# Threshold masks of the codebook quantizer: element type, scaling of the comparison, and mask buffering

A Trainium2 kernel in Tile, reviewed for correctness before it was run.

## The reference

~~~python
import numpy as np
import jax
import jax.numpy as jnp
def _softmax(x, axis=-1):
    return jax.nn.softmax(x, axis=axis)
def _gelu(x):
    return jax.nn.gelu(x, approximate=True)
def _silu(x):
    return jax.nn.silu(x)
def _sigmoid(x):
    return jax.nn.sigmoid(x)
def _layernorm(x, axis=-1, eps=1e-05):
    m = jnp.mean(x, axis=axis, keepdims=True)
    v = jnp.var(x, axis=axis, keepdims=True)
    return (x - m) / jnp.sqrt(v + eps)
def _scatter_add(tgt, idx, src, axis=0):
    return tgt.at[idx].add(src)
def _segment_sum(src, seg, n):
    return jax.ops.segment_sum(src, seg, n)
kernel_name = 'mk_adaln_ffn_d1_seqx_r2_033c92'
def setup_inputs(seed: int=0):
    np.random.seed(seed)
    _w = jnp.asarray
    def _rec_inputs():
        import jax
        import jax.numpy as jnp
        _rk = jax.random.key(seed)
        x = -0.000125 + 0.9999 * jax.random.normal(jax.random.fold_in(_rk, 1), (32, 128, 2048), jnp.float32)
        _lenS = 128 - jax.random.randint(jax.random.fold_in(_rk, 7), (32,), 0, max(1, 128 // 4) + 1, jnp.int32)
        _lenS2 = 128 - jax.random.randint(jax.random.fold_in(_rk, 8), (32,), 0, max(1, 128 // 4) + 1, jnp.int32)
        condB_codebook = -0.0625 + 0.715345 * jax.random.normal(jax.random.fold_in(_rk, 11), (32,), jnp.float32)
        return (x, condB_codebook)
    x, condB_codebook = _rec_inputs()
    def _L0_cond_setup():
        import jax, jax.numpy as jnp
        import numpy as np
        GROUP = 128
        LORA_ALPHA = 32.0
        LORA_RANK = 64
        key = jax.random.key(seed)
        k1, k2, k3, k4 = jax.random.split(key, 4)
        O, I = (2048, 2048)
        x = jax.random.normal(k1, (4, 1024, I), dtype=jnp.float32)
        weight = jax.random.normal(k2, (O, I), dtype=jnp.float32) * 0.02
        wg = weight.reshape(O, I // GROUP, GROUP)
        scale_log = jnp.log(jnp.clip(jnp.max(jnp.abs(wg), axis=2, keepdims=True), 1e-05))
        codebook = jnp.array([-1.0, -0.25, 0.0, 1.0], dtype=jnp.float32)
        lora_A = jax.random.normal(k3, (LORA_RANK, I), dtype=jnp.float32) * 0.02
        lora_B = jax.random.normal(k4, (O, LORA_RANK), dtype=jnp.float32) * 0.02
        return {'x': x, 'weight': weight, 'scale_log': scale_log, 'codebook': codebook, 'lora_A': lora_A, 'lora_B': lora_B}
    _L0_cond_all = _L0_cond_setup()
    _L0_cond_in = {k: v for k, v in _L0_cond_all.items() if k in ('weight', 'scale_log', 'lora_A', 'lora_B')}
    del _L0_cond_all
    def _L0_ffn_setup():
        import jax, jax.numpy as jnp
        import numpy as np
        B, S, D, O, R, E = (4, 1024, 2048, 2048, 16, 8)
        SCALING = 32.0 / 16.0
        key = jax.random.key(seed)
        ks = jax.random.split(key, 7)
        x = jax.random.normal(ks[0], (B, S, D), dtype=jnp.float32)
        W_base = jax.random.normal(ks[1], (O, D), dtype=jnp.float32) * 0.02
        b_base = jnp.zeros((O,), dtype=jnp.float32)
        A_w = jax.random.normal(ks[2], (R, D), dtype=jnp.float32) * 0.02
        B_w = jax.random.normal(ks[3], (O, R), dtype=jnp.float32) * 0.02
        router_w = jax.random.normal(ks[4], (E, D), dtype=jnp.float32) * 0.02
        cores = jax.random.normal(ks[5], (E, R, R), dtype=jnp.float32)
        return {'x': x, 'W_base': W_base, 'b_base': b_base, 'A_w': A_w, 'B_w': B_w, 'router_w': router_w, 'cores': cores}
    _L0_ffn_all = _L0_ffn_setup()
    _L0_ffn_in = {k: v for k, v in _L0_ffn_all.items() if k in ('W_base', 'b_base', 'A_w', 'B_w', 'router_w', 'cores')}
    del _L0_ffn_all
    return {'x': x, 'condB_codebook': condB_codebook, 'L0_cond_weight': _L0_cond_in['weight'], 'L0_cond_scale_log': _L0_cond_in['scale_log'], 'L0_cond_lora_A': _L0_cond_in['lora_A'], 'L0_cond_lora_B': _L0_cond_in['lora_B'], 'L0_ffn_W_base': _L0_ffn_in['W_base'], 'L0_ffn_b_base': _L0_ffn_in['b_base'], 'L0_ffn_A_w': _L0_ffn_in['A_w'], 'L0_ffn_B_w': _L0_ffn_in['B_w'], 'L0_ffn_router_w': _L0_ffn_in['router_w'], 'L0_ffn_cores': _L0_ffn_in['cores']}
def reference(x, condB_codebook, L0_cond_weight, L0_cond_scale_log, L0_cond_lora_A, L0_cond_lora_B, L0_ffn_W_base, L0_ffn_b_base, L0_ffn_A_w, L0_ffn_B_w, L0_ffn_router_w, L0_ffn_cores):
    import jax
    import jax.numpy as jnp
    def _L0_cond_ref(x, weight, scale_log, codebook, lora_A, lora_B):
        import jax, jax.numpy as jnp
        import numpy as np
        GROUP = 128
        LORA_ALPHA = 32.0
        LORA_RANK = 64
        O, I = weight.shape
        lora_delta = lora_B @ lora_A * (LORA_ALPHA / LORA_RANK)
        cb = codebook / jnp.clip(jnp.max(jnp.abs(codebook)), 1e-08)
        scale = jnp.exp(scale_log)
        wg = (weight + lora_delta).reshape(O, I // GROUP, GROUP)
        normalized = wg / scale
        thresholds = (cb[:-1] + cb[1:]) * 0.5
        idx = jnp.searchsorted(thresholds, normalized, side='left')
        quantized = cb[idx]
        w = jax.lax.stop_gradient(quantized - normalized) + normalized
        w_q = (w * scale).reshape(O, I)
        w_eff = w_q + lora_delta
        return x @ w_eff.T
    def _L0_ffn_ref(x, W_base, b_base, A_w, B_w, router_w, cores):
        import jax, jax.numpy as jnp
        import numpy as np
        B, S, D, O, R, E = (4, 1024, 2048, 2048, 16, 8)
        SCALING = 32.0 / 16.0
        result = jnp.einsum('bsd,od->bso', x, W_base) + b_base
        ax = jnp.einsum('bsd,rd->bsr', x, A_w)
        probs = jax.nn.softmax(jnp.einsum('bsd,ed->bse', x, router_w), axis=-1)
        per_expert = jnp.einsum('bsr,erq->bseq', ax, cores)
        mixed = jnp.einsum('bseq,bse->bsq', per_expert, probs)
        result = result + jnp.einsum('bsr,or->bso', mixed, B_w) * SCALING
        return result
    x = x + _L0_ffn_ref(_L0_cond_ref(x, L0_cond_weight, L0_cond_scale_log, condB_codebook, L0_cond_lora_A, L0_cond_lora_B), L0_ffn_W_base, L0_ffn_b_base, L0_ffn_A_w, L0_ffn_B_w, L0_ffn_router_w, L0_ffn_cores)
    return x
_drawn_inputs = setup_inputs
def setup_inputs(seed=0):
    import zlib
    import numpy as np
    out = dict(_drawn_inputs(seed))
    spreads = {'L0_ffn_b_base': (0.0, 0.1)}
    factors = {}
    for name, (base, spread) in spreads.items():
        noise = np.random.default_rng([zlib.crc32(name.encode()), seed]).standard_normal(out[name].shape)
        drawn = base * np.exp(spread * noise) if base else spread * noise
        out[name] = jnp.asarray(drawn.astype(out[name].dtype))
    for name, factor in factors.items():
        out[name] = (out[name] * factor).astype(out[name].dtype)
    return out
~~~

## The kernel before

This version passed the check below.

Parts that the change does not touch are left out, as marked.

~~~python
from contextlib import ExitStack
from itertools import chain
import concourse.bass as bass
import concourse.tile as tile
from concourse import mybir
from concourse.bass import ts
from concourse.masks import make_identity
from concourse._compat import with_exitstack
F32 = mybir.dt.float32
BF16 = mybir.dt.bfloat16
U16 = mybir.dt.uint16
U32 = mybir.dt.uint32
I32 = mybir.dt.int32
AF = mybir.ActivationFunctionType
ALU = mybir.AluOpType
AX = mybir.AxisListType
PSUM = bass.MemoryType.PSUM
DRAM = bass.MemoryType.DRAM
P = 128
BIG = 3.0e38
LORA_SCALE = 32.0 / 64.0
MIX_SCALE = 32.0 / 16.0
def quantizer_tables(nc, work, const, psum, cb, index, beside):
    K = cb.shape[1]
    levels = K.bit_length() - 1
    assert K == 1 << levels == 32
    v = nc.vector
    def new(name, n=K):
        return work.tile([P, n], F32, name=name)
    column = new("column")
    v.transpose(column, index)
    column = column[:, 0:1]
    before = new("before")
    v.tensor_scalar(before, index, column, None, ALU.is_lt)
    t = new("t")
    v.memset(t, BIG)
    lo, hi = new("lo"), new("hi")
    v.memset(lo, -BIG)
    v.memset(hi, BIG)
    def leaves():
        for d in range(levels):
            n, k = 1 << d, K >> (d + 1)
            node = t[:, k - 1 : k + (n - 1) * 2 * k : 2 * k].unsqueeze(2).to_broadcast([P, n, k])
            low = lo.rearrange("p (n c) -> p n c", n=n)[:, :, k : 2 * k]
            high = hi.rearrange("p (n c) -> p n c", n=n)[:, :, 0:k]
            yield v.tensor_tensor(low, low, node, ALU.max)
            yield v.tensor_tensor(high, high, node, ALU.min)
    beside = chain(beside, leaves())
    top, rtop = new("top", 1), new("rtop", 1)
    v.tensor_reduce(top, cb, AX.X, ALU.max, apply_absolute_value=True)
    next(beside, None)
    v.tensor_scalar(top, top, 1e-8, None, ALU.max)
    next(beside, None)
    v.reciprocal(rtop, top)
    next(beside, None)
    v.tensor_scalar(cb, cb, rtop, None, ALU.mult)
    next(beside, None)
    v.tensor_tensor(t[:, 0 : K - 1], cb[:, 0 : K - 1], cb[:, 1:K], ALU.add)
    next(beside, None)
    v.tensor_scalar(t[:, 0 : K - 1], t[:, 0 : K - 1], 0.5, None, ALU.mult)
    next(beside, None)
    own = new("own")
    v.transpose(own, t)
    next(beside, None)
    own = own[:, 0:1]
    same, rank = new("same"), new("rank")
    v.scalar_tensor_tensor(same, t, own, before, ALU.is_equal, ALU.mult)
    next(beside, None)
    v.scalar_tensor_tensor(same, t, own, same, ALU.is_lt, ALU.add)
    next(beside, None)
    some = new("some", 1)
    def row(out, total):
        wide = new(f"wide_{out.name}")
        v.tensor_copy(wide, total.to_broadcast([P, K]))
        next(beside, None)
        v.transpose(out, wide)
        next(beside, None)
    v.tensor_reduce(some, same, AX.X, ALU.add)
    next(beside, None)
    row(rank, some)
    v.scalar_tensor_tensor(same, rank, column, t, ALU.is_equal, ALU.mult)
    next(beside, None)
    mine = new("mine", 1)
    v.tensor_reduce(mine, same, AX.X, ALU.add)
    next(beside, None)
    neg_t = const.tile([P, K], F32, name="neg_t")
    minus = new("minus", 1)
    v.tensor_scalar(minus, mine, -1.0, 0.0, ALU.mult, ALU.add)
    next(beside, None)
    row(neg_t, minus)
    for _ in beside:
        pass
    v.scalar_tensor_tensor(lo, lo, mine, cb, ALU.is_le, ALU.mult)
    next(beside, None)
    v.scalar_tensor_tensor(lo, hi, mine, lo, ALU.is_gt, ALU.mult)
    next(beside, None)
    value = new("value", 1)
    v.tensor_reduce(value, lo, AX.X, ALU.add)
    next(beside, None)
    step = psum.tile([P, K], F32, name="step")
    row(step, value)
    base = const.tile([P, 5], F32, name="base")
    v.tensor_tensor(base[:, 0:1], step[:, 0:1], cb[:, 0:1], ALU.subtract)
    next(beside, None)
    v.tensor_copy(base[:, 2:3], step[:, 0:1])
    next(beside, None)
    v.tensor_tensor(base[:, 1:2], step[:, 1:2], base[:, 2:3], ALU.subtract)
    next(beside, None)
    v.tensor_copy(base[:, 3:4], step[:, 1:2])
    next(beside, None)
    v.tensor_tensor(base[:, 3:4], step[:, 2:3], base[:, 3:4], ALU.subtract)
    next(beside, None)
    v.tensor_scalar(base[:, 2:5:2], neg_t[:, 1:3], -1.0, None, ALU.mult)
    next(beside, None)
    return neg_t, step, base
def exp_exact(nc, v, work, out, x, n):
    shape = list(x.shape)
    k, r, y, spare = (work.tile(shape, F32, name=f"exp_{a}{n}") for a in ("k", "r", "y", "spare"))
    bits = work.tile(shape, I32, name=f"exp_bits{n}")
    half = 1.5 * 2.0**23
    def fused(out, in0, scalar, in1, op0, op1):
        if v is nc.vector:
            v.scalar_tensor_tensor(out, in0, scalar, in1, op0, op1)
        else:
            v.tensor_scalar(spare, in0, scalar, None, op0)
            v.tensor_tensor(out, spare, in1, op1)
    yield v.tensor_scalar(x, x, -87.0, 88.0, ALU.max, ALU.min)
    yield v.tensor_scalar(k, x, 1.44269504088896341, half, ALU.mult, ALU.add)
    yield v.tensor_scalar(k, k, half, None, ALU.subtract)
    yield fused(r, k, -0.693359375, x, ALU.mult, ALU.add)
    yield fused(r, k, 2.12194440e-4, r, ALU.mult, ALU.add)
    yield v.tensor_scalar(y, r, 1.9875691500e-4, None, ALU.mult)
    for c in (1.3981999507e-3, 8.3334519073e-3, 4.1665795894e-2, 1.6666665459e-1, 5.0000001201e-1):
        yield fused(y, y, c, r, ALU.add, ALU.mult)
    yield v.tensor_tensor(y, y, r, ALU.mult)
    yield v.tensor_tensor(y, y, r, ALU.add)
    yield v.tensor_scalar(bits, k, 127.0, float(1 << 23), ALU.add, ALU.mult)
    yield fused(out, y, 1.0, bits.bitcast(F32), ALU.add, ALU.mult)
@with_exitstack
def adaln_ffn_kernel(
    ctx: ExitStack,
    tc: tile.TileContext,
    xT: bass.AP,
    codebook: bass.AP,
    weight: bass.AP,
    scale_log: bass.AP,
    lora_A: bass.AP,
    lora_B: bass.AP,
    lora_BT: bass.AP,
    wbT: bass.AP,
    bias: bass.AP,
    raT: bass.AP,
    bwT: bass.AP,
    cores: bass.AP,
    outT: bass.AP,
):
    nc = tc.nc
    D, N = xT.shape
    NS, _, NM, _ = weight.shape
    NB = wbT.shape[0]
    OQ = wbT.shape[3]
    O = NB * OQ
    BC = OQ // 4
    NOB = O // P
    NI = D // P
    R = lora_A.shape[0]
    NRA = raT.shape[2]
    Q = bwT.shape[0]
    E = NRA - Q
    K = codebook.shape[0]
    T = K - 1
    F = NM * P
    RP = 32
    TG = 1024
    HT = TG // 2
    QT = TG // 4
    NG = N // TG
    NSUB = TG // P
    OUTER = [1, 5, 6, 2, 3, 7, 4]
    INNER = [1, 6, 5, 2, 7, 3, 4]
    slot = {m: i for i, m in enumerate(OUTER)}
    place = {m: i for i, m in enumerate((1, 2, 4, 5, 6, 3, 7))}
    NK = NS // 4
    HB = NK * 2
    strip = [j * NK + k for k in range(NK) for j in range(4)]
    const = ctx.enter_context(tc.tile_pool(name="const", bufs=1))
    dram = ctx.enter_context(tc.tile_pool(name="dram", bufs=1, space=DRAM))
    rac = const.tile([P, NS, RP], F32, name="rac")
    nc.gpsimd.memset(rac, 0.0)
    cb = const.tile([P, K], F32, name="cb")
    ident = const.tile([P, P], F32, name="ident")
    ones = const.tile([P, 1], F32, name="ones")
    accs = [const.tile([P, HT], F32, name=f"accs_{h}") for h in range(2)]
    cores_sb = const.tile([P, 4, RP], F32, name="cores_sb")
    bw_sb = const.tile([P, NOB // 4, P], F32, name="bw_sb")
    def constants():
# ... lines 197 to 201 left out
        for j in range(4):
            nc.sync.dma_start(cores_sb[:, j, 0:Q], cores)
            for rows, what in ((slice(RP * j, RP * j + Q), bwT), (slice(RP * j + Q, RP * j + Q + 1), bias)):
                nc.sync.dma_start(
                    bw_sb[rows].rearrange("q (f n) p -> q f n p", n=2),
                    what.rearrange("q (f j n p) -> q j f n p", j=4, n=2, p=P)[:, j],
                )
    wc_dram = [
        [dram.tile([P, 4, 4, BC], F32, name=f"wc_dram{g}{b}") for b in range(NB)] for g in range(NK)
    ]
    s_dram = dram.tile([7, 7, P, NK, OQ], F32, name="s_dram")
    UP = {1: 0, 2: 1, 7: 2, 4: 3}
    MORE = {5: 0, 6: 1, 3: 2}
    PAIRS = [(1, 2), (7, 4), (5, 6), (3,)]
# ... lines 216 to 242 left out
    def some(g, b, ms):
        which, at = ("up", UP) if ms[0] in UP else ("more", MORE)
        return cols[g, b][which][:, at[ms[0]] : at[ms[0]] + len(ms)]
    def inner_some(v, g, b, ms, z):
        z = z.rearrange("p (o m c) -> p o m c", m=4, c=BC)
# ... lines 248 to 250 left out
    def put(g, b, ms, q=nc.sync):
        c = ts(b, BC)
        y, z = some(g, b, ms), cols[g, b][ms]
        step = slot[ms[-1]] - slot[ms[0]] or 1
        to = s_dram[slot[ms[0]] : slot[ms[-1]] + 1 : step].rearrange("k m p g o -> p k m g o")
        for n in range(len(ms)):
            q.dma_start(to[:, n, 1:3, g, c], y[:, n, 1])
# ... lines 258 to 266 left out
    with ExitStack() as sa:
        sa.enter_context(tc.manual_schedule())
        lap = sa.enter_context(tc.tile_pool(name="lap", bufs=4))
        cl = sa.enter_context(tc.tile_pool(name="cl", bufs=1))
        xsp = sa.enter_context(tc.tile_pool(name="xsp", bufs=4))
        spool = sa.enter_context(tc.tile_pool(name="spool", bufs=2))
        wcp = sa.enter_context(tc.tile_pool(name="wcp", bufs=3))
        big1 = sa.enter_context(tc.tile_pool(name="big1", bufs=1))
        apool = sa.enter_context(tc.tile_pool(name="apool", bufs=3))
        ca = sa.enter_context(tc.tile_pool(name="ca", bufs=1))
        wpool = sa.enter_context(tc.tile_pool(name="wpool", bufs=2))
        zp = sa.enter_context(tc.tile_pool(name="zp", bufs=2))
        psum_t = sa.enter_context(tc.tile_pool(name="psum_t", bufs=1, space=PSUM))
        psum_d = sa.enter_context(tc.tile_pool(name="psum_d", bufs=1, space=PSUM))
        psum_m = sa.enter_context(tc.tile_pool(name="psum_m", bufs=3, space=PSUM))
        psum_a = sa.enter_context(tc.tile_pool(name="psum_a", bufs=2, space=PSUM))
        acc = [psum_a.tile([P, HT], F32, tag="acc", name=f"acc_{h}") for h in range(2)]
        scale = ca.tile([P, NS, NM], F32, name="scale")
        rscale = ca.tile([P, NS, NM], F32, name="rscale")
        lora_BT_sb = ca.tile([2 * R, 2, 4, P], F32, name="lora_BT_sb")
        strips = {}
        def load_w(i, n=1):
            w = wpool.tile([P, NM, P], F32, tag="w", name=f"w_{i}")
            for h in range(n):
                m = ts(h, NM // n)
                nc.sync.dma_start(w[:, m], weight[strip[i]][:, m])
            strips.setdefault(i, {})["w"] = w
        def load_la(i, q=nc.sync):
            la = lap.tile([2 * R, P], F32, tag="la", name=f"la_{i}")
            for h in range(2):
                q.dma_start(la[h * R : h * R + R], lora_A[:, ts(strip[i], P)])
            strips.setdefault(i, {})["la"] = la
        def delta(i, f):
            d = psum_d.tile([P, NM // 2, P], F32, tag="d", name=f"d_{i}_{f}")
            for n in range(4):
                for h in range(2):
                    rows = slice(h * R, h * R + R)
                    nc.tensor.matmul(
                        d[:, 4 * h + n, :], lora_BT_sb[rows, f, n, :], strips[i]["la"][rows],
                        start=True, stop=True,
                    )
            strips[i]["d"] = d
        def half(i, f, t):
            return strips[i][t][:, ts(f, NM // 2), :]
        def new_a(i):
            strips[i]["a"] = apool.tile([P, NM, P], F32, tag="a", name=f"a_{i}")
        def lora_part(i, f):
            w = half(i, f, "w")
            nc.vector.scalar_tensor_tensor(w, strips[i]["d"], LORA_SCALE, w, ALU.mult, ALU.add)
        def rescaled(i, f, v=nc.vector):
            w = half(i, f, "w")
            r = rscale[:, strip[i], ts(f, NM // 2)]
            v.tensor_tensor(w, w, r.unsqueeze(2).to_broadcast([P, NM // 2, P]), ALU.mult)
        mpool = sa.enter_context(tc.tile_pool(name="mpool", bufs=2))
        mpool0 = sa.enter_context(tc.tile_pool(name="mpool0", bufs=1))
        with tc.tile_pool(name="tables", bufs=1) as tables:
            index = tables.tile([P, K], F32, name="index")
            nc.vector.memset(index[:, 0:1], 0.0)
            for d in range(K.bit_length() - 1):
                nc.vector.tensor_scalar(index[:, 1 << d : 2 << d], index[:, 0 : 1 << d], float(1 << d), None, ALU.add)
            log = tables.tile([P, NS * NM], F32, name="log")
            nc.scalar.dma_start(log, scale_log.rearrange("p s m -> p (s m)"))
            nc.sync.dma_start(cb, codebook.partition_broadcast(P))
            for h in range(2):
                nc.sync.dma_start(
                    lora_BT_sb[h * R : h * R + R], lora_BT.rearrange("r (f h n p) -> r h f n p", h=2, n=4, p=P)[:, h]
                )
            load_la(0, nc.scalar)
            load_w(0, 2)
            new_a(0)
            load_w(1)
            for i in range(1, 3):
                load_la(i)
            flat, rflat = (a.rearrange("p s m -> p (s m)") for a in (scale, rscale))
            first_scales = exp_exact(nc, nc.vector, tables, flat[:, 0:NM], log[:, 0:NM], 0)
            neg_t, step, base = quantizer_tables(nc, tables, const, psum_t, cb, index, first_scales)
            nc.vector.reciprocal(rflat[:, 0:NM], flat[:, 0:NM])
            nc.scalar.copy(strips[0]["a"].rearrange("p m i -> p (m i)"), cb[:, 0:1].to_broadcast([P, F]))
            for _ in exp_exact(nc, nc.gpsimd, tables, flat[:, NM:], log[:, NM:], 1):
                pass
            for f in range(2):
                delta(0, f)
                lora_part(0, f)
                rescaled(0, f)
        ypool = sa.enter_context(tc.tile_pool(name="ypool", bufs=1))
        big0 = sa.enter_context(tc.tile_pool(name="big0", bufs=1))
        lora_B_sb = zp.tile([P, NM, R], F32, tag="z", name="lora_B_sb")
        nc.sync.dma_start(lora_B_sb, lora_B.rearrange("(m p) r -> p m r", p=P))
        NST = NB // 2
        wb = []
        for b in range(NST):
            t = (big0, big1)[b].tile([P, NM, OQ], F32, tag="wb", name=f"wb_{b}")
            for h in range(2):
                m = ts(h, NM // 2)
                nc.sync.dma_start(t[:, m, :], wbT[b][:, m, :])
            wb.append(t)
        ra_sb = cl.tile([P, NM, NRA], F32, name="ra_sb")
        nc.sync.dma_start(ra_sb, raT)
        NC = 4
        CM = NM // NC
        stream = [(b, c) for b in range(NST, NB) for c in range(NC)] * (NS + 1)
        pieces = []
        def load_piece(q=nc.sync):
            if len(pieces) < len(stream):
                b, c = stream[len(pieces)]
                t = wcp.tile([P, CM, OQ], F32, tag="wbp", name=f"wbp_{len(pieces)}")
                q.dma_start(t, wbT[b][:, ts(c, CM), :])
                pieces.append(t)
        for _ in range(3):
            load_piece()
        taken = iter(range(len(stream)))
        def scaled(i, f):
            if f == 0:
                new_a(i)
            nc.scalar.mul(half(i, f, "a"), strips[i]["d"], LORA_SCALE)
        def normalize(i, f):
            w = half(i, f, "w")
            nc.gpsimd.tensor_tensor(w, w, half(i, f, "a"), ALU.add)
            rescaled(i, f, nc.gpsimd)
        def level_0(i, f, part):
            q, a = half(i, f, "w"), half(i, f, "a")
            if part == 0:
                strips[i]["sg"] = mpool0.tile([P, NM // 2, P], BF16, tag="sg", name=f"sg_{i}_{f}")
                nc.scalar.activation(strips[i]["sg"], q, AF.Relu, bias=neg_t[:, 0:1])
            sg = strips[i]["sg"]
            if part == 1:
                nc.scalar.activation(sg, sg, AF.Sign)
            if part == 2:
                nc.scalar.activation(a, sg, AF.Identity, bias=cb[:, 0:1], scale=base[:, 0:1])
        def more_levels(i, f):
            a = half(i, f, "a")
            lv = mpool0.tile([P, NM // 2, P], F32, tag="lv", name=f"lv_{i}_{f}")
            v = nc.gpsimd
            for c in (1, 3):
                v.tensor_scalar(lv, half(i, f, "w"), base[:, c + 1 : c + 2], base[:, c : c + 1], ALU.is_gt, ALU.mult)
                v.tensor_tensor(a, a, lv, ALU.add)
        def new_mask(i, r):
            return mpool.tile([P, F], BF16, tag="above", name=f"above_{i}_{r}")
        def raise_to(i, r, above, f, n):
            c = ts(f, F // n)
            q = strips[i]["w"].rearrange("p m i -> p (m i)")[:, c]
            a = strips[i]["a"].rearrange("p m i -> p (m i)")[:, c]
            nc.scalar.activation(above[:, c], q, AF.Relu, bias=neg_t[:, r : r + 1])
            nc.vector.copy_predicated(
                a, above[:, c].bitcast(U16), step[:, r : r + 1].to_broadcast([P, F // n])
            )
        def quantize(i, at):
            for r in range(3 if i else 2, T):
                raise_to(i, r, new_mask(i, r), 0, 1)
                for do in at.get(r - 3, []):
                    do()
        def straight_through(i):
            last = i == NS - 1
            n = 4 if last else 2
            for h in range(n):
                m = ts(h, NM // n)
                w, a = strips[i]["w"][:, m, :], strips[i]["a"][:, m, :]
                sc = scale[:, strip[i], m].unsqueeze(2).to_broadcast([P, NM // n, P])
                v = nc.vector if last else nc.gpsimd
                v.tensor_tensor(a, a, w, ALU.subtract)
                v.tensor_tensor(a, a, w, ALU.add)
                v.tensor_tensor(a, a, sc, ALU.mult)
        lora_c = cl.tile([2 * R, NB // 2, OQ], F32, name="lora_c")
        lora_r = cl.tile([R, NRA], F32, name="lora_r")
        def lora_columns(pair):
            ps = psum_m.tile([P, OQ], F32, tag="m", name=f"lc_{pair}")
            for c in range(NC):
                t = [wb[pair][:, ts(c, CM), :], pieces[next(taken)]]
                for m in range(CM):
                    for h in range(2):
                        nc.tensor.matmul(
                            ps[h * R : h * R + R],
                            lora_B_sb[:, CM * c + m, :],
                            t[h][:, m, :],
                            start=c == 0 and m == 0,
                            stop=c == NC - 1 and m == CM - 1,
                            tile_position=(0, h * R),
                            skip_group_check=True,
                        )
                load_piece()
            nc.scalar.mul(lora_c[:, pair, :], ps, LORA_SCALE)
        def lora_router():
            ps = psum_m.tile([P, OQ], F32, tag="m", name="lc_r")
# ... lines 450 to 454 left out
        def low_rank(i, bs):
            for b in bs:
                rows = slice(b // NST * R, b // NST * R + R)
                nc.tensor.matmul(
                    strips[i][b], strips[i]["la"][rows], lora_c[rows, b % NST, :],
                    start=False, stop=True,
                )
        def multiply(i, b, c):
            if c == 0:
                strips[i][b] = psum_m.tile([P, OQ], F32, tag="m", name=f"m_{i}_{b}")
            ps = strips[i][b]
            t = wb[b][:, ts(c, CM), :] if b < NST else pieces[next(taken)]
            for m in range(CM):
                nc.tensor.matmul(
                    ps, strips[i]["a"][:, CM * c + m, :], t[:, m, :], start=c == 0 and m == 0, stop=False
                )
            if c == 0 and b == strip[i] % 4:
                nc.tensor.matmul(ps[:, ts(strip[i] // 4, BC)], ident, ident, start=False, stop=False)
            if b >= NST:
                load_piece(nc.scalar if i == NS - 1 else nc.sync)
        def multiply_router(i):
            ps = psum_m.tile([P, OQ], F32, tag="m", name=f"m_{i}_r")
            for m in range(NM):
                nc.tensor.matmul(
                    ps[:, :NRA], strips[i]["a"][:, m, :], ra_sb[:, m, :], start=(m == 0), stop=False
                )
            nc.tensor.matmul(ps[:, :NRA], strips[i]["la"][:R], lora_r, start=False, stop=True)
            strips[i]["r"] = ps
        def keep(i, b):
            out = spool.tile([P, 4, BC], F32, tag="out", name=f"out_{i}_{b}")
            nc.scalar.copy(out.rearrange("p q c -> p (q c)"), strips[i][b])
            (nc.scalar if i == NS - 1 else nc.sync).dma_start(wc_dram[i // 4][b][:, i % 4], out)
        def keep_router(i):
            nc.scalar.copy(rac[:, strip[i], 0:NRA], strips[i]["r"][:, :NRA])
        def load_route(i):
            strips[i]["x"] = []
            for n in range(4):
                x = xsp.tile([P, 2 * HT], F32, tag="xs", name=f"xs_{i}_{n}")
                nc.sync.dma_start(x, xT[ts(strip[i], P), ts(n, 2 * HT)])
                strips[i]["x"].append(x)
        def route(i):
            for n in range(8):
                j = n % 4
                nc.tensor.matmul(
                    acc[n // 4][RP * j : RP * j + RP],
                    rac[:, strip[i], :],
                    strips[i]["x"][n // 2][:, ts(n % 2, HT)],
                    start=i == 0,
                    stop=i == NS - 1,
# ... lines 504 to 507 left out
        def first_fetch(h):
            g = NK - 1
            t = ypool.tile([P, 2048], F32, tag="up", name=f"first_{h}")
            z = ypool.tile([P, 1536], F32, tag="more", name=f"first_z_{h}")
# ... lines 512 to 522 left out
        def first_put(h):
            y, z = first[h]
            y = y.rearrange("p b a k c -> p b a (k c)")
            c = ts(h, 2 * BC)
            to = s_dram[slot[1]].rearrange("m p g o -> p m g o")
            nc.gpsimd.dma_start(to[:, 0, NK - 1, c], y[:, 0, 0])
            nc.gpsimd.dma_start(to[:, 1:3, NK - 1, c], y[:, 1])
            nc.gpsimd.dma_start(to[:, 3:7, NK - 1, c], z[:, 0])
        def late_columns():
            t = big0.tile([P, NM, OQ], F32, tag="wb", name="late").rearrange("p m o -> p (m o)")
            for n, b in enumerate((0, 2)):
                f = t[:, 3584 * n : 3584 * n + 3584]
                columns(NK - 1, b, f[:, 0:2048], f[:, 2048:3584])
                fetch(NK - 1, b, range(3))
            for b in (0, 2):
                fetch(NK - 1, b, (3,))
            for b in (0, 2):
                if b == 0:
                    z = ypool.tile([P, 2048], F32, tag="up", name="late_z0")
                    z = (z[:, 0:1024], z[:, 1024:2048], t[:, 7168:8192])
                else:
                    more = ypool.tile([P, 1536], F32, tag="more", name="late_z1")
                    z = ypool.tile([P, 2048], F32, tag="up", name="late_z2")
                    z = (more[:, 0:1024], z[:, 0:1024], z[:, 1024:2048])
                last_outer(b)
                last_inner(b, (5, 6), z[0])
                last_inner(b, (2, 7), z[1])
                last_inner(b, (3,), z[2][:, 0:512])
                last_inner(b, (4,), z[2][:, 512:1024])
                last_put(b, (5, 6), (2, 7), (3,), (4,))
        made = {5: [(0, 0)], 6: [(0, 1)], 7: [(0, 2)], 8: [(0, 3)], 9: [(1, 0)], 10: [(1, 1)],
                11: [(1, 2)], 12: [(1, 3)], 13: [(2, 0)], 14: [(2, 1)], 15: [(2, 2), (2, 3)]}
        def products(i, bs, c):
            for b in bs:
                multiply(i, b, c)
            if c == NC - 1:
                low_rank(i, bs)
        masks = mpool.tile([P, F], BF16, tag="above", name="above_0_1")
        for f in range(2):
            c = ts(f, F // 2)
            q = strips[0]["w"].rearrange("p m i -> p (m i)")[:, c]
            a = strips[0]["a"].rearrange("p m i -> p (m i)")[:, c]
            above = mpool.tile([P, F // 2], F32, tag="above", name=f"above_0_0{f}")
            nc.scalar.activation(above, q, AF.Relu, bias=neg_t[:, 0:1])
            nc.vector.copy_predicated(a, above.bitcast(U32), step[:, 0:1].to_broadcast([P, F // 2]))
            raise_to(0, 1, masks, f, 2)
        constants()
        for i in range(NS):
            at = {}
            def behind(r, f, *args):
                at.setdefault(r, []).append(lambda: f(*args))
            if i > 1:
                products(i - 2, (3, 1), NC - 1)
                route(i - 2)
                behind(5, keep, i - 2, 3)
                behind(6, keep, i - 2, 1)
            if i + 1 < NS:
                delta(i + 1, 0)
                if i > 0:
                    behind(3, load_w, i + 1)
                behind(7, scaled, i + 1, 0)
                behind(8, normalize, i + 1, 0)
                for f, (a, b, c) in enumerate(((10, 12, 14), (16, 18, 20))):
                    behind(a, level_0, i + 1, f, 0)
                    behind(b, level_0, i + 1, f, 1)
                    behind(c, level_0, i + 1, f, 2)
                    behind(c, more_levels, i + 1, f)
                behind(11, scaled, i + 1, 1)
                behind(11, normalize, i + 1, 1)
            if i > 0:
                behind(9, load_route, i - 1)
                for c in range(2):
                    behind(2 + 3 * c, products, i - 1, (2, 0), c)
                if i + 1 < NS:
                    behind(7, delta, i + 1, 1)
                for c in range(2, NC):
                    behind(2 + 3 * c, products, i - 1, (2, 0), c)
                behind(13, multiply_router, i - 1)
                behind(17, keep, i - 1, 2)
                behind(19, keep, i - 1, 0)
                for c in range(NC - 1):
# ... lines 604 to 613 left out
            for n, (g, b) in enumerate(made.get(i, [])):
# ... lines 615 to 617 left out
                def begin(g, b):
                    columns(
                        g, b,
                        ypool.tile([P, 2048], F32, tag="up", name=f"up_{g}_{b}"),
                        ypool.tile([P, 1536], F32, tag="more", name=f"more_{g}_{b}"),
                    )
                    fetch(g, b)
                def inner_pair(g, b, ms):
                    z = zp.tile([P, 1024], F32, tag="z", name=f"z_{g}_{b}_{ms[0]}")
# ... lines 627 to 661 left out
        for h in range(2):
            nc.scalar.copy(accs[h], acc[h])
    ctx.enter_context(tc.manual_schedule())
    def pool(name, bufs=1, **kwargs):
        return ctx.enter_context(tc.tile_pool(name=name, bufs=bufs, reuse_waits="tile", **kwargs))
# ... lines 667 to 683 left out
    def load_x(tag, g, ih, th):
        x = (xpA if tag == "xA" else xp).tile([P, HB, HT], F32, tag=tag, name=f"{tag}_{g}_{ih}{th}")
        for h in range(2):
            c = ts(h, HB // 2)
            nc.sync.dma_start(x[:, c], xTr[:, ts(2 * ih + h, HB // 2), ts(2 * g + th, HT)])
        live[tag] = x
    def load_s(n):
        k, m = OUTER[n // 7 % 7], INNER[n % 7]
        s = stp.tile([P, NK, OQ], F32, tag="s", name=f"s_{n}")
        nc.sync.dma_start(s, s_dram[slot[k], place[m]])
        state["s", n] = s
    def blk(x, a, b):
        return x[:, a * NK : (a + 1) * NK, b * QT : (b + 1) * QT]
    def outer(out, in0, in1, piece):
        c = ts(piece, HB // 4)
        nc.vector.tensor_tensor(live[out][:, c], live[in0][:, c], live[in1][:, c], ALU.subtract)
    OPERAND = {1: "xA", 5: "xB", 6: "xC", 2: "xA", 3: "xB", 7: "xA", 4: "xC"}
    def inner(n, t):
        x = live[OPERAND[OUTER[n % 7]]]
        out = tp.tile([P, NK, QT], F32, tag=f"t{t}", name=f"t{t}_{n}")
# ... lines 704 to 711 left out
    KEY = {1: "a", 2: "a", 6: "b", 5: "c", 3: "c", 7: "d", 4: "e"}
    PER = HT // QT
    def new_z(n):
        o, m = n // 7, INNER[n % 7]
        state["z", o, KEY[m]] = ps_z.tile([P, NK, QT], F32, tag="z", name=f"z_{n}")
    def product(n):
# ... lines 718 to 727 left out
        for c in range(NK):
            for k in range(NK):
                nc.tensor.matmul(
                    z[:, c, :],
                    s[:, k, ts(c, P)],
                    rhs[:, k, :],
                    start=not more and k == 0 and c % PER == 0,
# ... lines 735 to 739 left out
    MIXED = {2: (0, 0), 3: (0, 1), 7: (1, 1), 4: (1, 2)}
    def mixture(n):
# ... lines 742 to 746 left out
        for turn in range(2):
            for i in range(4):
# ... lines 749 to 758 left out
                )
    def bufs(g):
        return {t: state.get((t, g)) for t in ("M1", "M5", "U2", "C12")}
    def new(t, g):
        state[t, g] = home[t].tile([P, HB, HT], F32, tag=t, name=f"{t}_{g}")
        return state[t, g]
    def temp(t, o):
        state[t, o] = up.tile([P, NK, QT], F32, tag=t, name=f"{t}_{o}")
        return state[t, o]
    def block(g, o, a, b, ps, how):
        kind = OUTER[o % 7]
# ... lines 770 to 783 left out
        else:
            c = cp.tile([P, NK, QT], F32, tag="c", name=f"c_{o}_{a}{b}")
# ... lines 786 to 831 left out
    def logits(g):
        ps = ps_z.tile([P, 2 * NK, P], F32, tag="z", name=f"ra_{g}")
        for n in range(4):
            nc.tensor.matmul(ps[:, n], accs[g // 2][:, ts(n, P)], ident, start=True, stop=True)
        state["ra", g] = ps
    def softmax(g):
        ra = rp.tile([P, NSUB, NRA], F32, tag="ra", name=f"ra_sb_{g}")
# ... lines 839 to 842 left out
        stat = rp.tile([P, NSUB], F32, tag="stat", name=f"stat_{g}")
        nc.vector.tensor_reduce(stat, lg, AX.X, ALU.max)
        e = rp.tile([P, NSUB, E], F32, tag="e", name=f"e_{g}")
        nc.vector.tensor_tensor(e, lg, stat.unsqueeze(2).to_broadcast([P, NSUB, E]), ALU.subtract)
        nc.scalar.activation(e, e, AF.Exp)
        total = rp.tile([P, NSUB], F32, tag="total", name=f"total_{g}")
        nc.vector.tensor_reduce(total, e, AX.X, ALU.add)
        nc.vector.reciprocal(total, total)
        nc.vector.tensor_tensor(e, e, total.unsqueeze(2).to_broadcast([P, NSUB, E]), ALU.mult)
        z = rp.tile([P, NSUB, E, Q], F32, tag="zt", name=f"zt_{g}")
        for j in range(NSUB):
            nc.vector.tensor_tensor(
                z[:, j],
                e[:, j, :].unsqueeze(2).to_broadcast([P, E, Q]),
                ra[:, j, 0:Q].unsqueeze(1).to_broadcast([P, E, Q]),
                ALU.mult,
            )
        state["zt", g] = z.rearrange("p j e r -> p j (e r)")
    def flip(g):
        z = state["zt", g]
        ps = ps_z.tile([P, NSUB, P], F32, tag="z", name=f"zt_ps_{g}")
# ... lines 864 to 866 left out
    def mix(g):
        mx = rp.tile([P, 3, 3, QT], F32, tag="mx", name=f"mx_{g}")
        ps = ps_z.tile([P, 2, HT], F32, tag="z", name=f"mx_ps_{g}")
        for h in range(2):
# ... lines 871 to 874 left out
            nc.scalar.activation(
                mx[:, h, 0:2].rearrange("p b c -> p (b c)"), ps[:, h], AF.Identity, bias=ones,
                scale=MIX_SCALE,
            )
        nc.vector.tensor_tensor(mx[:, 2, 0:2], mx[:, 1, 0:2], mx[:, 0, 0:2], ALU.subtract)
# ... lines 880 to 885 left out
    def store_half(t, g, ph, th, a):
        c = HB * ph + NK * a
        nc.sync.dma_start(outr[:, c : c + NK, ts(2 * g + th, HT)], state[t, g][:, ts(a, NK)])
    def store_last(t, g, ph, th):
        c = HB * ph + NK
# ... lines 891 to 918 left out
    def last_fetch(b, t, q):
        buf = home[t].tile([P, 4096], F32, tag=t, name=f"last_{b}")
        columns(NK - 1, b, buf[:, 0:2048], buf[:, 2048:3584])
        fetch(NK - 1, b, q=q)
    NP = 49
# ... lines 924 to 931 left out
    zs = home["M5"].tile([P, 4096], F32, tag="M5", name="last_z")
    zs = [zs[:, ts(h, 1024)] for h in range(4)]
    zs += [cp.tile([P, 1024], F32, tag="c", name=f"last_z{h}") for h in range(2)]
    for n, b in enumerate((1, 3)):
# ... lines 936 to 970 left out
):
    import numpy as np
    a = {k: np.asarray(v) for k, v in locals().items() if k != "np"}
    O, D = a["L0_cond_weight"].shape
    nm, ns, nb = O // P, D // P, 4
    ra = np.concatenate([a["L0_ffn_A_w"], a["L0_ffn_router_w"]], axis=0)
    return {
        "xT": a["x"].reshape(-1, D).T,
        "codebook": a["condB_codebook"],
# ... lines 980 to 984 left out
        "wbT": a["L0_ffn_W_base"].T.reshape(nm, P, 4, nb, -1).transpose(3, 1, 0, 2, 4).reshape(nb, P, nm, -1),
        "bias": a["L0_ffn_b_base"].reshape(1, -1),
        "raT": ra.T.reshape(nm, P, -1).transpose(1, 0, 2),
        "bwT": a["L0_ffn_B_w"].T,
        "cores": a["L0_ffn_cores"].reshape(-1, a["L0_ffn_cores"].shape[2]),
    }
def kernel(**inputs):
# ... lines 992 to 994 left out
    shape = np.asarray(inputs["x"]).shape
    nc = bacc.Bacc("TRN2", target_bir_lowering=False, num_devices=1)
    arrays, args = {}, []
    for name, v in _layouts(**inputs).items():
        v = np.ascontiguousarray(v)
        arrays[f"in_{name}"] = v
        args.append(
            nc.dram_tensor(f"in_{name}", v.shape, mybir.dt.from_np(v.dtype), kind="ExternalInput").ap()
        )
    n, d = shape[0] * shape[1], shape[2]
    args.append(nc.dram_tensor("outT", (d, n), F32, kind="ExternalOutput").ap())
    with tile.TileContext(nc) as tc:
        adaln_ffn_kernel(tc, *args)
    r = run_bass_kernel_spmd(nc, [arrays], core_ids=[0])
    return np.ascontiguousarray(r.results[0]["outT"].T).reshape(shape)
~~~

## The change

The quantizer's threshold masks shrink from two bytes per element to one, so four masks fit where two did and ScalarE can run further ahead of VectorE. Each mask is `Relu(GAIN*q - GAIN*t)` written as float8e5 and read by `copy_predicated` as uint8. The gain of 2^126 keeps any realistic positive difference from rounding to zero in the narrow type, and overflow is allowed because only "non-zero" matters. The first strip's special float32 masks go away, and its first two thresholds use the same helper as the rest.

~~~diff
--- before.py
+++ after.py
@@ -7,18 +7,19 @@
 from concourse.masks import make_identity
 from concourse._compat import with_exitstack
 F32 = mybir.dt.float32
 BF16 = mybir.dt.bfloat16
-U16 = mybir.dt.uint16
-U32 = mybir.dt.uint32
+F8 = mybir.dt.float8e5
+U8 = mybir.dt.uint8
 I32 = mybir.dt.int32
 AF = mybir.ActivationFunctionType
 ALU = mybir.AluOpType
 AX = mybir.AxisListType
 PSUM = bass.MemoryType.PSUM
 DRAM = bass.MemoryType.DRAM
 P = 128
 BIG = 3.0e38
+GAIN = 2.0**126
 LORA_SCALE = 32.0 / 64.0
 MIX_SCALE = 32.0 / 16.0
 def quantizer_tables(nc, work, const, psum, cb, index, beside):
     K = cb.shape[1]
@@ -84,9 +85,9 @@
     v.tensor_reduce(mine, same, AX.X, ALU.add)
     next(beside, None)
     neg_t = const.tile([P, K], F32, name="neg_t")
     minus = new("minus", 1)
-    v.tensor_scalar(minus, mine, -1.0, 0.0, ALU.mult, ALU.add)
+    v.tensor_scalar(minus, mine, -GAIN, 0.0, ALU.mult, ALU.add)
     next(beside, None)
     row(neg_t, minus)
     for _ in beside:
         pass
@@ -109,9 +110,9 @@
     v.tensor_copy(base[:, 3:4], step[:, 1:2])
     next(beside, None)
     v.tensor_tensor(base[:, 3:4], step[:, 2:3], base[:, 3:4], ALU.subtract)
     next(beside, None)
-    v.tensor_scalar(base[:, 2:5:2], neg_t[:, 1:3], -1.0, None, ALU.mult)
+    v.tensor_scalar(base[:, 2:5:2], neg_t[:, 1:3], -1.0 / GAIN, None, ALU.mult)
     next(beside, None)
     return neg_t, step, base
 def exp_exact(nc, v, work, out, x, n):
     shape = list(x.shape)
@@ -316,9 +317,9 @@
         def rescaled(i, f, v=nc.vector):
             w = half(i, f, "w")
             r = rscale[:, strip[i], ts(f, NM // 2)]
             v.tensor_tensor(w, w, r.unsqueeze(2).to_broadcast([P, NM // 2, P]), ALU.mult)
-        mpool = sa.enter_context(tc.tile_pool(name="mpool", bufs=2))
+        mpool = sa.enter_context(tc.tile_pool(name="mpool", bufs=4))
         mpool0 = sa.enter_context(tc.tile_pool(name="mpool0", bufs=1))
         with tc.tile_pool(name="tables", bufs=1) as tables:
             index = tables.tile([P, K], F32, name="index")
             nc.vector.memset(index[:, 0:1], 0.0)
@@ -386,9 +387,9 @@
         def level_0(i, f, part):
             q, a = half(i, f, "w"), half(i, f, "a")
             if part == 0:
                 strips[i]["sg"] = mpool0.tile([P, NM // 2, P], BF16, tag="sg", name=f"sg_{i}_{f}")
-                nc.scalar.activation(strips[i]["sg"], q, AF.Relu, bias=neg_t[:, 0:1])
+                nc.scalar.activation(strips[i]["sg"], q, AF.Relu, bias=neg_t[:, 0:1], scale=GAIN)
             sg = strips[i]["sg"]
             if part == 1:
                 nc.scalar.activation(sg, sg, AF.Sign)
             if part == 2:
@@ -400,16 +401,16 @@
             for c in (1, 3):
                 v.tensor_scalar(lv, half(i, f, "w"), base[:, c + 1 : c + 2], base[:, c : c + 1], ALU.is_gt, ALU.mult)
                 v.tensor_tensor(a, a, lv, ALU.add)
         def new_mask(i, r):
-            return mpool.tile([P, F], BF16, tag="above", name=f"above_{i}_{r}")
+            return mpool.tile([P, F], F8, tag="above", name=f"above_{i}_{r}")
         def raise_to(i, r, above, f, n):
             c = ts(f, F // n)
             q = strips[i]["w"].rearrange("p m i -> p (m i)")[:, c]
             a = strips[i]["a"].rearrange("p m i -> p (m i)")[:, c]
-            nc.scalar.activation(above[:, c], q, AF.Relu, bias=neg_t[:, r : r + 1])
+            nc.scalar.activation(above[:, c], q, AF.Relu, bias=neg_t[:, r : r + 1], scale=GAIN, saturate=False)
             nc.vector.copy_predicated(
-                a, above[:, c].bitcast(U16), step[:, r : r + 1].to_broadcast([P, F // n])
+                a, above[:, c].bitcast(U8), step[:, r : r + 1].to_broadcast([P, F // n])
             )
         def quantize(i, at):
             for r in range(3 if i else 2, T):
                 raise_to(i, r, new_mask(i, r), 0, 1)
@@ -556,17 +557,12 @@
             for b in bs:
                 multiply(i, b, c)
             if c == NC - 1:
                 low_rank(i, bs)
-        masks = mpool.tile([P, F], BF16, tag="above", name="above_0_1")
+        masks = [new_mask(0, r) for r in range(2)]
         for f in range(2):
-            c = ts(f, F // 2)
-            q = strips[0]["w"].rearrange("p m i -> p (m i)")[:, c]
-            a = strips[0]["a"].rearrange("p m i -> p (m i)")[:, c]
-            above = mpool.tile([P, F // 2], F32, tag="above", name=f"above_0_0{f}")
-            nc.scalar.activation(above, q, AF.Relu, bias=neg_t[:, 0:1])
-            nc.vector.copy_predicated(a, above.bitcast(U32), step[:, 0:1].to_broadcast([P, F // 2]))
-            raise_to(0, 1, masks, f, 2)
+            for r in range(2):
+                raise_to(0, r, masks[r], f, 2)
         constants()
         for i in range(NS):
             at = {}
             def behind(r, f, *args):
~~~

## The check

The check is the build for the chip, then a run in the instruction-level simulator with its race detector on. The run must end, and the outputs must be finite and agree with the reference within bounds. The ways it can end:

A. it passes
B. a data race: two accesses to the same memory (SBUF, PSUM or DRAM) that nothing orders, a PSUM bank conflict among them
C. a semaphore race: a wait that different increments can meet, or an increment or clear that is not ordered with a wait and can change what the wait sees
D. deadlock or hang: instructions wait on each other for ever, whether the build finds the cycle, the simulator stops, or the run times out
E. NaN or inf turns up in an output or on the way
F. wrong values: finite, but they differ from the reference by more than the check allows
G. a read of memory that was never written or still holds another tile's data, or an access out of bounds
H. the build refuses the kernel: no space, an operand or instruction that the hardware rules do not allow, or a check of the builder such as low-precision accumulation
I. the chip stops the program with an error

## The review, before the run

**Non-finite values on the way (least trusted place).** `t` is filled with `BIG` and only `t[:, 0 : K - 1]` is overwritten, so `t[:, 31]` stays 3.0e38. On partitions 31, 63, 95 and 127, `mine` is that value.

There `v.tensor_scalar(minus, mine, -GAIN, 0.0, ...)` computes 3.0e38 × 8.5e37, which is -inf in fp32. `row(neg_t, minus)` copies and transposes it into `neg_t[:, 31]`. The version before held a finite -3.0e38 there.

No arithmetic uses that column. Biases are `neg_t[:, r : r + 1]` with r < T = 31, and `base` takes `neg_t[:, 1:3]`. `lo`, `hi` and `value` use `mine`, not `minus`. No 0·inf or inf−inf is formed, so no NaN follows. The -inf is harmless unless the simulator objects to infinities in intermediates.

The masks also hold inf by design. Almost every positive difference times 2^126 exceeds float8e5's range, and `saturate=False` lets it overflow. The only reader is `above[:, c].bitcast(U8)`, where inf is a non-zero byte and +0 is zero. No float reader exists.

**fp32 range of the comparison.** Codebook entries are divided by their largest magnitude, so |t| ≤ 1. With lora_delta's deviation near 1.6e-3 and group maxima around 0.04 or more, |q| stays near 1.2 at worst. The sum is at most about 2.2 · 2^126 = 1.9e38, below 3.4e38. `level_0` keeps bf16, which holds that value, and `AF.Sign` brings it back to 0 or 1.

**Exactness.** Scaling by a power of two is exact for q and t. The Trainium skill's ScalarE page gives scale and bias as one fused multiply-add with a single rounding, so the result is zero exactly when q equals t. A positive difference vanishes in float8e5 only near 2^-143 or below, far under the spacing of these values. The side='left' rule (q > t) is kept, and ties give +0. `base[:, 2:5:2]` multiplies by -1/GAIN = -2^-126, a normal fp32 number, so the thresholds for `more_levels` return exactly.

**All consumers of `neg_t`.** `level_0` and `raise_to` both gained `scale=GAIN`, and `base` divides it out. The removed float32 first mask was the remaining unscaled use. No visible reader still expects an unscaled threshold.

**Space.** F = 16·128 = 2048. Before: 2 slots × 4096 B. Now: 4 slots × 2048 B. Both are 8 KiB per partition.

**Slots and order.** `masks = [new_mask(0, r) for r in range(2)]` is first written in the order r = 0, 1. Both halves of each are written before the r = 2 mask. Masks 0 to 3 fill four slots, and mask 4 waits for mask 0's last `copy_predicated`. That instruction depends on earlier ScalarE masks, on `a` and on `step`, all written before it. ScalarE can lead by four masks instead of two, which relaxes the waits, so no new cycle appears.

**Strip 0.** Each half runs r = 0 then r = 1 on the same `a` slice. VectorE writes thresholds in ascending order, as before, and `quantize(0)` starts at r = 2. ScalarE's initial fill of `a` is still ordered by the tile dependency. Each half's mask slice is written before it is read, with matching `c = ts(f, F // n)`.

**Build rules.** The predicate's width already differed from the fp32 data (U16 before), so uint8 changes only the width. Mask and data shapes match: F/2 columns for strip 0's first two thresholds, F afterwards. A one-byte SBUF operand may start anywhere, by the Trainium skill's SBUF page. The `saturate` keyword and the uint8 predicate are not confirmed by code shown, which leaves a small build risk.

**PSUM, DMA, semaphores.** No bank, transfer or explicit increment changes. `step` remains a PSUM read by VectorE as before.

Open question: whether an unused -inf in `neg_t[:, 31]`, or inf in the float8 masks, trips a finiteness check. Everything that reaches the output is finite and equal to the old result.

Chances: A 0.52, B 0.01, C 0.01, D 0.02, E 0.30, F 0.05, G 0.01, H 0.07, I 0.01.

Forecast: A

## The result

The version produced NaN or inf.

~~~text
NonfiniteError: minus_223 has 128 nonfinite elements, 3.125%
~~~

## The repair

A later version passed the same check. Against the failing version:

~~~diff
--- before.py
+++ after.py
@@ -80,19 +80,21 @@
     next(beside, None)
     row(rank, some)
     v.scalar_tensor_tensor(same, rank, column, t, ALU.is_equal, ALU.mult)
     next(beside, None)
     mine = new("mine", 1)
     v.tensor_reduce(mine, same, AX.X, ALU.add)
     next(beside, None)
     neg_t = const.tile([P, K], F32, name="neg_t")
     minus = new("minus", 1)
-    v.tensor_scalar(minus, mine, -GAIN, 0.0, ALU.mult, ALU.add)
+    v.tensor_scalar(minus, mine, 2.0, -GAIN, ALU.min, ALU.mult)
+    next(beside, None)
+    v.tensor_scalar(minus, minus, 0.0, None, ALU.add)
     next(beside, None)
     row(neg_t, minus)
     for _ in beside:
         pass
     v.scalar_tensor_tensor(lo, lo, mine, cb, ALU.is_le, ALU.mult)
     next(beside, None)
     v.scalar_tensor_tensor(lo, hi, mine, lo, ALU.is_gt, ALU.mult)
     next(beside, None)
     value = new("value", 1)
~~~

## Why

**The fault.** `quantizer_tables` fills the threshold tile with a sentinel, `v.memset(t, BIG)`, where `BIG = 3.0e38`. It then overwrites only `t[:, 0 : K - 1]`, so with K = 32 one sentinel stays in every row.

Ranking sorts the 32 entries. `v.tensor_reduce(mine, same, AX.X, ALU.add)` leaves on each partition the entry whose rank is that partition's number within its block of 32. The sentinel has rank 31, so it lands on partitions 31, 63, 95 and 127. Every other partition holds a real threshold of magnitude at most 1.

The change turned the negation into `v.tensor_scalar(minus, mine, -GAIN, 0.0, ALU.mult, ALU.add)` with `GAIN = 2.0**126`, about 8.5e37. For a real threshold the product is at most 8.5e37 and is finite. For the sentinel it is about -2.6e76, far beyond the fp32 limit of 3.4e38, and becomes -inf. The version before multiplied by -1.0 and got -3.0e38, which is finite.

**The message.** `minus` is [P, 1] and has 128 elements, of which four are -inf. The tool counts 128, and 3.125% makes the total 4096. Both numbers fit a read of `minus` through `v.tensor_copy(wide, total.to_broadcast([P, K]))` in `row(neg_t, minus)`: 4 partitions × 32 repeats is 128, and 128 × 32 is 4096. That the report comes from this read is inferred from the counts. The message names the tile but not the instruction.

**The repair.** `v.tensor_scalar(minus, mine, 2.0, -GAIN, ALU.min, ALU.mult)` clamps before it scales. The sentinel becomes 2.0 × -2^126 = -2^127, about -1.7e38, which is finite. Real thresholds are at most 1 and pass through the clamp unchanged, so the usable columns of `neg_t` keep their values. This line removes the infinity at its source and does not hide it from the check.

The second instruction, `v.tensor_scalar(minus, minus, 0.0, None, ALU.add)`, does not remove the infinity. One `tensor_scalar` has two operations, and the clamp took the place of the earlier `+ 0.0`. The added instruction keeps that addition, which turns the -0.0 of a zero threshold into +0.0. The extra `next(beside, None)` only continues the interleaving.

**What had nothing to do with it.** The float8e5 masks, the `saturate=False` keyword, the uint8 bitcast, the four mask slots and the rewritten first strip are all unchanged by the repair, and the repaired version passed.

**What is not settled.** In the code as printed, `neg_t[:, 31]` is never used: biases take column r below T = 31 (or column 0), and `base` takes `neg_t[:, 1:3]`. The failing version would then have produced the same output as the repaired one, but that was not run. Omitted lines could hold another reader.

## On a chip

By the code as printed the -inf would do no harm on a chip, because it passes through `minus` and the copy inside `row` to `neg_t[:, 31]`, which no printed instruction uses as a bias or factor; the objection shown is the checker's. This rests on the code, and a chip run of the failing version is not shown.

## The review in hindsight

The review found the cause and chose another letter. Its first section named the line, the four partitions and the product: "3.0e38 × 8.5e37, which is -inf in fp32". It then wrote "The -inf is harmless unless the simulator objects to infinities in intermediates", left that as an open question, gave E 0.30 and forecast A.

The step that went wrong was to judge the infinity by whether it reaches the output. Case E reads "in an output or on the way", so a certain -inf in an intermediate tile should have outweighed the argument that column 31 is unused.

"No arithmetic uses that column" was also too narrow a question. The review itself said that `row(neg_t, minus)` copies and transposes the value, so instructions do read the -inf even though no arithmetic depends on it. Having traced a certain overflow, it should have placed most of its weight on E.

Its second suspicion, infinities in the float8 masks, did not matter: the repair leaves those masks alone and the repaired version passed. Its trace of the remaining range, the scaled difference near 1.9e38 and the exact return of the thresholds in `base`, is consistent with that pass.

## What to carry to other kernels

When a constant factor is introduced into a tile, multiply it by the sentinels and padding in that tile as well as by the real data. A sentinel of 3.0e38 has only about 13% of headroom below the fp32 limit, so almost any gain overflows it. A non-finite value in a lane that no result uses can still fail a run that checks intermediates. One remedy is to clamp the sentinel to a value beyond the real range before scaling; check that the scaled clamp is finite, that it still does the sentinel's work wherever it is read, and that any operation the clamp displaces is kept.
